# A change to a kernel

A Trainium2 kernel in Tile. Each change is traced through the code before it is run; then its result is given, and at the end why.

## The inputs

The reference program's inputs, by name, type and shape:

~~~text
x: float32 [32, 128, 128]
ctx_1024: float32 [32, 128, 128]
mask_1x1xSxS2_if1: int32 [1, 1, 128, 128]
L0_attn_w_qkv: float32 [384, 128]
L0_attn_w_out: float32 [128, 128]
L0_xattn_Wq: float32 [128, 128]
L0_xattn_bq: float32 [128]
L0_xattn_Wk: float32 [128, 128]
L0_xattn_bk: float32 [128]
L0_xattn_Wv: float32 [128, 128]
L0_xattn_bv: float32 [128]
L0_xattn_Wo: float32 [128, 128]
L0_xattn_bo: float32 [128]
L0_ffn_Wq: float32 [128, 128]
L0_ffn_Wk: float32 [128, 128]
L0_ffn_Wv: float32 [128, 128]
L0_ffn_Wo: float32 [128, 128]
L0_ffn_Wff: float32 [128, 128]
L1_attn_w_qkv: float32 [128, 384]
L1_xattn_Wq: float32 [128, 128]
L1_xattn_bq: float32 [128]
L1_xattn_Wk: float32 [128, 128]
L1_xattn_bk: float32 [128]
L1_xattn_Wv: float32 [128, 128]
L1_xattn_bv: float32 [128]
L1_xattn_Wo: float32 [128, 128]
L1_xattn_bo: float32 [128]
L1_ffn_W_up: float32 [64, 1024]
L1_ffn_A_up: float32 [64, 64, 32]
L1_ffn_B_up: float32 [64, 64, 32]
L1_ffn_scale_up: float32 [1]
L1_ffn_bias_up: float32 [4096]
L1_ffn_W_down: float32 [64, 4096]
L1_ffn_A_down: float32 [64, 32, 64]
L1_ffn_B_down: float32 [64, 32, 64]
L1_ffn_scale_down: float32 [1]
L1_ffn_bias_down: float32 [1024]
L2_attn_w_in: float32 [384, 128]
L2_attn_b_in: float32 [384]
L2_attn_conv_w: float32 [384, 3]
L2_attn_conv_b: float32 [384]
L2_attn_w1: float32 [64, 33]
L2_attn_b1: float32 [64]
L2_attn_w2: float32 [256, 64]
L2_attn_b2: float32 [256]
L2_attn_filt_bias: float32 [2, 128]
L2_attn_filt_decay: float32 [2, 128]
L2_attn_w_out: float32 [128, 128]
L2_attn_b_out: float32 [128]
L2_xattn_W_q: float32 [128, 128]
L2_xattn_b_q: float32 [128]
L2_xattn_W_k: float32 [128, 128]
L2_xattn_b_k: float32 [128]
L2_xattn_W_v: float32 [128, 128]
L2_xattn_b_v: float32 [128]
L2_xattn_W_out: float32 [128, 128]
L2_xattn_b_out: float32 [128]
L2_ffn_W1: float32 [512, 128]
L2_ffn_b1: float32 [512]
L2_ffn_W2: float32 [128, 512]
L2_ffn_b2: float32 [128]
L2_ffn_scale: float32 []
L3_attn_Wq: float32 [128, 1024]
L3_attn_Wk: float32 [128, 1024]
L3_attn_Wv: float32 [128, 1024]
L3_attn_W_pre_th: float32 [16, 16]
L3_attn_W_post_th: float32 [16, 16]
L3_attn_mem_k: float32 [16, 4, 64]
L3_attn_mem_v: float32 [16, 4, 64]
L3_attn_head_scale_params: float32 [1, 16, 1, 1]
L3_attn_Wg: float32 [128, 1024]
L3_attn_bg: float32 [1024]
L3_attn_Wo: float32 [1024, 128]
L3_xattn_wq: float32 [128, 128]
L3_xattn_bq: float32 [128]
L3_xattn_wk: float32 [128, 128]
L3_xattn_bk: float32 [128]
L3_xattn_wv: float32 [128, 128]
L3_xattn_bv: float32 [128]
L3_ffn_Wqkv: float32 [6, 128, 3072]
L3_ffn_q_scale: float32 [6, 64]
L3_ffn_k_scale: float32 [6, 64]
L3_ffn_Wo: float32 [6, 1024, 128]
L3_ffn_ln_g: float32 [6, 128]
L3_ffn_ln_b: float32 [6, 128]
L3_ffn_W1: float32 [6, 128, 682]
L3_ffn_b1: float32 [6, 682]
L3_ffn_W2: float32 [6, 341, 128]
L3_ffn_b2: float32 [6, 128]
~~~

## The kernel

This version passes the check below. Parts that the changes do not touch are left out, as marked.

~~~python
import math
from contextlib import ExitStack
import ml_dtypes
import numpy as np
import concourse.bacc as bacc
import concourse.bass as bass
import concourse.tile as tile
from concourse import mybir
from concourse.bass_utils import run_bass_kernel_spmd
from concourse.masks import make_identity
F32 = mybir.dt.float32
BF16 = mybir.dt.bfloat16
# ... lines 13 to 16 left out
AX = mybir.AxisListType
PSUM = bass.MemoryType.PSUM
DRAM = bass.MemoryType.DRAM
NB = 32
S = 128
# ... lines 22 to 53 left out
def _cols(i):
# ... lines 55 to 62 left out
    for j in range(3):
        rows = slice(j * 128, (j + 1) * 128)
# ... lines 65 to 92 left out
def _constants():
    p = np.arange(128)
    f = np.float32
    bf = ml_dtypes.bfloat16
# ... lines 97 to 101 left out
    small = [
        (p[:, None] % 32 // 8 == np.arange(4)),
        (p[:, None] // 32 == np.arange(4)),
        (p[:, None] // 64 == np.arange(2)),
        (p[:, None] % 32),
        (p[:, None] % 64),
        (p[:, None] // 4 == np.arange(32)),
        (p[:, None] // 2 == np.arange(64)),
        (p[:, None] % 8 == np.arange(8)),
        (p[:, None] == 2 * np.arange(8) + 1),
        (p[:, None] == np.arange(4)),
    ]
    c["small"] = np.concatenate([a.astype(f) for a in small], axis=1)
    c["big"] = np.stack([
        (p[:, None] + p[None, :] == 127),
        (p[:, None] + 1 == p[None, :]),
        (p[None, :] // 8 % 4 == p[:, None] // 32),
        (p[:, None] % 4 == p[None, :] // 32),
        (p[:, None] % 2 == p[None, :] // 64),
    ], axis=1).astype(f)
    q, k = p[:, None], p[None, :]
    causal = np.where(k > q, f(-125.0), f(0.0))
    band = np.where((k > q) | (q > k + 32), f(-1.0e30), f(0.0))
# ... lines 125 to 130 stand in the diff
    fr = t[:, None] * inv[None, :]
    fr = np.concatenate([fr, fr], -1)
    base = ((half + f(0.4 * 64)) / f(1.4 * 64)).astype(f)
    power = (t - 64) / f(16)
    sc = np.power(base[None, :], power[:, None]).astype(f)
    sc = np.concatenate([sc, sc], -1)
    sgn = np.where(np.arange(64) < 32, f(-1), f(1))
    cos, sin = np.cos(fr).astype(f), (np.sin(fr) * sgn).astype(f)
    c["rot"] = np.stack([np.stack([cos * sc, sin * sc], 1), np.stack([cos / sc, sin / sc], 1)], 1).astype(f)
    return {"c_" + n: np.ascontiguousarray(v) for n, v in c.items()}
SMALL = {}
_at = 0
for _n, _w in (("m4", 4), ("r4", 4), ("h2", 2), ("j32", 1), ("j64", 1), ("g32", 32), ("t64", 64), ("a8", 8),
# ... lines 144 to 146 left out
BIG = {n: j for j, n in enumerate(("anti", "shift", "bd", "lup", "ldn"))}
def _layout(i):
    mats, cols, rows = _mats(i), _cols(i), _rows(i)
    a = {
        "x": i["x"], "ctx": i["ctx_1024"],
        "mask": np.asarray(i["mask_1x1xSxS2_if1"]).reshape(128, 128),
        "mats": np.stack(list(mats.values()), axis=1),
        "cols": np.stack(list(cols.values()), axis=1),
        "rows": np.stack(list(rows.values()))[None],
    }
    wu = np.asarray(i["L1_ffn_W_up"]).reshape(64, 8, 128).transpose(2, 1, 0)
    a["wup"] = wu
    wd = np.asarray(i["L1_ffn_W_down"]).reshape(64, 64, 64).transpose(1, 2, 0)
    a["wdn"] = np.concatenate([wd, wd], axis=0)
    bu = np.asarray(i["L1_ffn_bias_up"]).reshape(64, 64)
    a["bup"] = np.concatenate([bu, bu], axis=0)
    a["bdn"] = np.tile(np.asarray(i["L1_ffn_bias_down"]).reshape(8, 128), (16, 1))
    au = np.asarray(i["L1_ffn_A_up"]).reshape(64, 64, 8, 4).transpose(0, 3, 2, 1).reshape(64, 32, 64)
    bu = np.asarray(i["L1_ffn_B_up"]).transpose(0, 2, 1)
    a["tup"] = np.concatenate([au, bu], axis=2).reshape(64 * 32, 128)
    ad = np.asarray(i["L1_ffn_A_down"]).reshape(64, 8, 4, 64).transpose(0, 3, 2, 1).reshape(64, 64, 32)
    bd = np.asarray(i["L1_ffn_B_down"]).transpose(0, 2, 1)
    a["tdn"] = np.concatenate([ad, bd], axis=2).reshape(64 * 64, 64)
    a["fw1"] = np.asarray(i["L2_attn_w1"]).T
    a["fw2"] = np.asarray(i["L2_attn_w2"]).T
    b2 = np.asarray(i["L2_ffn_b2"])
    z = np.zeros((128, 4), b2.dtype)
    z[:, 0] = b2
    a["lb"] = np.stack([np.asarray(i["L2_ffn_b1"]), z.reshape(512)])
    a["aw"] = np.concatenate([np.asarray(i[f"L3_attn_W{n}"]) for n in "qkvg"], axis=1)
    a["awo"] = np.asarray(i["L3_attn_Wo"]).reshape(8, 128, 128).transpose(1, 0, 2)
    a["abg"] = np.asarray(i["L3_attn_bg"]).reshape(1, 1024)
    pre = np.repeat(np.asarray(i["L3_attn_W_pre_th"]).T, 8, axis=0)
# ... lines 180 to 185 stand in the diff
    a["dwo"] = np.asarray(i["L3_ffn_Wo"]).reshape(DEPTH, 8, 128, 128).transpose(0, 2, 1, 3)
    w1 = np.asarray(i["L3_ffn_W1"])
    a["dw1"] = w1
    w2 = np.asarray(i["L3_ffn_W2"])
    w2 = np.concatenate([w2, np.asarray(i["L3_ffn_b2"])[:, None], np.zeros((DEPTH, 384 - 342, 128), w2.dtype)], axis=1)
    a["dw2"] = w2.reshape(DEPTH, 3, 128, 128).transpose(0, 2, 1, 3)
    qs = np.stack([np.asarray(i["L3_ffn_q_scale"]), np.asarray(i["L3_ffn_k_scale"])], axis=1)
    a["dqs"] = np.stack([qs, np.concatenate([qs[..., 32:], qs[..., :32]], -1)], axis=2).reshape(1, DEPTH * 256)
    a.update(_constants())
    return {n: np.ascontiguousarray(v) for n, v in a.items()}, list(mats), list(cols), list(rows)
class General:
    def __init__(self, ctx, tc, i, out, names):
        self.tc, self.nc, self.i, self.out = tc, tc.nc, i, out
        nc = self.nc
        mats, cols, rows = names
        self.mat_at = {n: j for j, n in enumerate(mats)}
        self.col_at = {n: j for j, n in enumerate(cols)}
        self.row_at = {n: j for j, n in enumerate(rows)}
        cp = self.cp = ctx.enter_context(tc.tile_pool(name="const", bufs=1))
        self.X = cp.tile([128, NB, 128], F32, name="X")
# ... lines 206 to 214 left out
        self.rows = load("rows")
        self.big = load("c_big")
        self.ident = cp.tile([128, 128], F32, name="ident")
        make_identity(nc, self.ident)
        self.identh = cp.tile([128, 2, 128], BF16, name="identh")
        nc.vector.tensor_copy(self.identh[:, 0, :], self.ident)
        nc.vector.tensor_scalar(self.identh[:, 1, :], self.ident, 80.0, None, ALU.mult)
# ... lines 222 to 225 left out
        self.mv = cp.tile([128, NB, 2], F32, name="mv")
        self.rstd = cp.tile([128, NB], F32, name="rstd")
    def load_x(self):
        for g in range(4):
            self.nc.sync.dma_start(out=self.X[:, 8 * g:8 * g + 8, :],
                                   in_=self.i["x"][8 * g:8 * g + 8].rearrange("b s d -> s b d"))
    def pools(self, es, pre=""):
        self.sp = es.enter_context(self.tc.tile_pool(name=pre + "small", bufs=4))
        self.ps2 = es.enter_context(self.tc.tile_pool(name=pre + "ps2", bufs=2, space=PSUM))
        self.ps1 = es.enter_context(self.tc.tile_pool(name=pre + "ps1", bufs=4, space=PSUM))
    general = True
    def run(self):
# ... lines 238 to 246 stand in the diff
        if self.general:
            self.l3_ffn()
    def all(self, pre=""):
        with ExitStack() as es:
# ... lines 251 to 257 stand in the diff
    def row(self, n):
        return self.rows[0:1, self.row_at[n], :]
    def sm(self, n):
        a, b = SMALL[n]
        return self.small[:, a:b]
    def bg(self, n):
        return self.big[:, BIG[n], :]
    def p1(self, shape, name="p1"):
        return self.ps1.tile(shape, F32, tag="p1", name=name)
    def p2(self, shape, name="p2"):
        return self.ps2.tile(shape, F32, tag="p2", name=name)
    def mm(self, out, lhsT, rhs, start=True, stop=True):
        self.nc.tensor.matmul(out, lhsT=lhsT, rhs=rhs, start=start, stop=stop)
    def stats(self, src, b):
        st = self.sp.tile([128, 6], F32, tag="bnst", name="bnst")
        self.nc.vector.bn_stats(st, src)
        self.nc.vector.bn_aggr(self.mv[:, b, :], st)
    def rstds(self, lo=0, hi=NB):
        r = self.rstd[:, lo:hi]
        self.nc.scalar.activation(r, self.mv[:, lo:hi, 1], AF.Sqrt, bias=self.eps)
        self.nc.vector.reciprocal(r, r)
    def norm4(self, wk, src, b4, name="xn"):
        xn = wk.tile([128, 4, 128], F32, tag=name, name=name)
        for j in range(4):
            b = 4 * b4 + j
            self.nc.vector.tensor_scalar(xn[:, j, :], src[:, b, :], self.mv[:, b, 0:1],
                                         self.rstd[:, b:b + 1], ALU.subtract, ALU.mult)
        return xn
    def trans4(self, wk, t, name="xnT"):
        p = self.p1([128, 512])
        for j in range(4):
            self.nc.tensor.transpose(p[:, 128 * j:128 * j + 128], t[:, j, :], self.ident)
        o = wk.tile([128, 512], F32, tag=name, name=name)
        self.nc.vector.tensor_copy(o, p)
        return o
    def addx(self, b, y):
        self.nc.vector.tensor_tensor(self.X[:, b, :], self.X[:, b, :], y, ALU.add)
        self.stats(self.X[:, b, :], b)
    def context(self, cx):
        nc = self.nc
        self.ctxT = cx.tile([128, NB * 128], F32, name="ctxT")
        with self.tc.tile_pool(name="ctxin", bufs=2) as wk:
            for g in range(8):
                t = wk.tile([128, 4, 128], F32, tag="ct", name="ct")
                nc.sync.dma_start(out=t, in_=self.i["ctx"][4 * g:4 * g + 4].rearrange("b s d -> s b d"))
                p = self.p1([128, 512])
                for j in range(4):
                    nc.tensor.transpose(p[:, 128 * j:128 * j + 128], t[:, j, :], self.ident)
                nc.scalar.copy(self.ctxT[:, 512 * g:512 * g + 512], p)
    def mha(self, pre, cross, scale, causal=False, mask=None, out=True):
        nc, tc = self.nc, self.tc
        ob = f"{pre}_bo" in self.row_at
        with ExitStack() as es:
            wk = es.enter_context(tc.tile_pool(name=pre, bufs=2))
            one = es.enter_context(tc.tile_pool(name=pre + "1", bufs=1))
# ... lines 313 to 323 left out
            for b4 in range(NB // 4):
# ... lines 325 to 328 left out
                qT = wk.tile([128, 512], F32, tag="qT", name="qT")
# ... lines 330 to 346 left out
                vp = self.p1([128, 512])
# ... lines 348 to 412 left out
    def l0_ffn(self):
        nc, tc = self.nc, self.tc
        scale = 128.0 ** -0.5
        with ExitStack() as es:
            wk = es.enter_context(tc.tile_pool(name="L0f", bufs=2))
            one = es.enter_context(tc.tile_pool(name="L0f1", bufs=1))
            Z = one.tile([128, NB, 128], F32, name="Z")
            ss = one.tile([128, NB], F32, name="ss")
            self.rstds()
            for b4 in range(NB // 4):
# ... lines 423 to 425 left out
                kT = wk.tile([128, 512], F32, tag="kT", name="kT")
# ... lines 427 to 434 left out
                vp = self.p1([128, 512])
# ... lines 436 to 490 left out
        q = wk.tile([128, 128], F32, tag="sq", name="sq")
        self.nc.scalar.activation(q, y, AF.Square, accum_out=out)
    def l2scale(self, ss):
        nc = self.nc
        nc.scalar.activation(ss, ss, AF.Sqrt)
        nc.vector.tensor_scalar(ss, ss, 1e-12, None, ALU.max)
        nc.vector.reciprocal(ss, ss)
# ... lines 498 to 517 left out
        R = wk.tile([128, 2, G, 2], F32, tag="R" + kind, name="R")
# ... lines 519 to 531 left out
    def l1_ffn(self):
        nc, tc, i = self.nc, self.tc, self.i
        with ExitStack() as es:
            wk = es.enter_context(tc.tile_pool(name="L1f", bufs=2))
            one = es.enter_context(tc.tile_pool(name="L1f1", bufs=1))
# ... lines 537 to 645 left out
    def l2_attn(self):
        nc, tc, i = self.nc, self.tc, self.i
        with ExitStack() as es:
            wk = es.enter_context(tc.tile_pool(name="L2a", bufs=2))
            one = es.enter_context(tc.tile_pool(name="L2a1", bufs=1))
            dr = es.enter_context(tc.tile_pool(name="L2ad", bufs=1, space=DRAM))
            flt = dr.tile([2, 128, 256], F32, name="flt")
            with tc.tile_pool(name="L2af", bufs=1) as fp:
# ... lines 654 to 722 left out
            tz = es.enter_context(tc.tile_pool(name="L2at", bufs=3))
            for n, (src, gate, dst) in enumerate(((V, X0, X0), (X0, X1, X1))):
                for c in range(8):
                    T = tz.tile([128, 16, 128], F32, tag="T", name="T")
# ... lines 727 to 742 left out
    def l2_ffn(self):
        nc, tc, i = self.nc, self.tc, self.i
        sc4 = self.col("scale_lora")[0:4]
        with ExitStack() as es:
            wk = es.enter_context(tc.tile_pool(name="L2f", bufs=2))
            one = es.enter_context(tc.tile_pool(name="L2f1", bufs=1))
# ... lines 749 to 796 left out
    def l3_xattn(self):
        nc, tc = self.nc, self.tc
        scale = 128.0 ** -0.5
        with ExitStack() as es:
            wk = es.enter_context(tc.tile_pool(name="L3x", bufs=2))
            self.rstds()
            for b4 in range(NB // 4):
                xnT = self.trans4(wk, self.norm4(wk, self.X, b4))
                kvT = self.ctxT[:, 512 * b4:512 * b4 + 512]
                qp = self.p1([128, 512])
                self.mm(qp, self.mat("L3x_q"), xnT)
                qT = wk.tile([128, 512], F32, tag="qT", name="qT")
                nc.scalar.activation(qT, qp, AF.Identity, bias=self.col("L3x_bq"))
                kp = self.p1([128, 512])
                self.mm(kp, self.mat("L3x_k"), kvT)
                kT = wk.tile([128, 512], F32, tag="kT", name="kT")
                nc.vector.tensor_scalar(kT, kp, self.col("L3x_bk"), None, ALU.add)
                vp = self.p1([128, 4, 128])
                sp = self.p1([128, 4, 128], "sp")
                for j in range(4):
                    c = slice(128 * j, 128 * j + 128)
                    self.mm(vp[:, j, :], kvT[:, c], self.mat("L3x_v"), stop=False)
                    self.mm(vp[:, j, :], self.ones, self.row("L3x_bv"), start=False)
                    self.mm(sp[:, j, :], qT[:, c], kT[:, c])
                v = wk.tile([128, 4, 128], F32, tag="v", name="v")
                nc.scalar.copy(v, vp)
                mx = wk.tile([128, 4], F32, tag="mx", name="mx")
                nc.vector.tensor_reduce(mx, sp, AX.X, ALU.max)
                t = wk.tile([128, 4, 128], F32, tag="t", name="t")
                nc.vector.tensor_tensor(t, sp, mx.unsqueeze(2).to_broadcast([128, 4, 128]), ALU.subtract)
                nc.scalar.activation(t, t, AF.Exp, scale=scale)
                rs = wk.tile([128, 4], F32, tag="rs", name="rs")
                nc.vector.tensor_reduce(rs, t, AX.X, ALU.add)
                nc.vector.reciprocal(rs, rs)
                PT = self.trans4(wk, t, "PT")
                for j in range(4):
                    b = 4 * b4 + j
                    y = self.p1([128, 128], "y")
                    self.mm(y, PT[:, 128 * j:128 * j + 128], v[:, j, :])
                    nc.vector.scalar_tensor_tensor(self.X[:, b, :], y, rs[:, j:j + 1], self.X[:, b, :],
                                                   ALU.mult, ALU.add)
                    self.stats(self.X[:, b, :], b)
    def l3_attn(self):
        nc, tc, i = self.nc, self.tc, self.i
        J = 132
        with ExitStack() as es:
            wk = es.enter_context(tc.tile_pool(name="L3a", bufs=1))
            w2 = es.enter_context(tc.tile_pool(name="L3a2", bufs=2))
            one = es.enter_context(tc.tile_pool(name="L3a1", bufs=1))
            dr = es.enter_context(tc.tile_pool(name="L3ad", bufs=2, space=DRAM))
            aw = one.tile([128, 4, 1024], F32, name="aw")
            nc.sync.dma_start(out=aw, in_=i["aw"].rearrange("d (w e) -> d w e", w=4))
            awo = one.tile([128, 8, 128], F32, name="awo")
# ... lines 850 to 852 left out
            hide = one.tile([128, 16 * J], F32, name="hide")
            nc.sync.dma_start(out=hide, in_=i["c_mem"])
            ath = one.tile([128, 48], F32, name="ath")
# ... lines 856 to 859 left out
            mix1 = one.tile([128, 16, 8], F32, name="mix1")
# ... lines 861 to 863 left out
            mix2 = one.tile([128, 16, 8], F32, name="mix2")
# ... lines 865 to 867 left out
            mk = w2.tile([4, 16, 64], F32, tag="raw", name="mk")
            nc.sync.dma_start(out=mk, in_=i["amk"].rearrange("m (h d) -> m h d", h=16))
            sq = wk.tile([4, 16, 64], F32, tag="sq", name="msq")
            nc.vector.tensor_tensor(sq, mk, mk, ALU.mult)
            ss = w2.tile([4, 16], F32, tag="ss", name="mss")
# ... lines 873 to 886 left out
                    ss = w2.tile([128, 2, 32], F32, tag="ss", name="ss")
                    for e in range(2):
                        x = xnT[:, 256 * pair + 128 * e:256 * pair + 128 * e + 128]
                        raw = w2.tile([128, 32, 64], F32, tag="raw", name="raw")
# ... lines 891 to 894 left out
                            sq = wk.tile([128, 16, 64], F32, tag="sq", name="sq")
# ... lines 896 to 904 left out
    def l3_attn_one(self, b, wk, w2, dr, raw, rn, x, aw, awo, abg, hide, mv, mix1, mix2, kT):
        nc = self.nc
        J = 132
        nc.gpsimd.tensor_tensor(raw, raw, rn.unsqueeze(2).to_broadcast([128, 32, 64]), ALU.mult)
        flat = raw.rearrange("p h d -> p (h d)")
        qT = wk.tile([128, 8, 128], F32, tag="qT", name="qT")
        for w, dst in ((0, qT), (1, kT[:, :, 4:J])):
# ... lines 912 to 917 left out
        dots = wk.tile([128, 8, 2, J], F32, tag="dots", name="dots")
        for c0, n in ((0, 3), (3, 3), (6, 2)):
# ... lines 920 to 926 left out
        scr = dr.tile([128, 16, J], F32, tag="scr", name="scr")
        nc.sync.dma_start(out=scr.rearrange("i g j -> i (g j)"), in_=dots.rearrange("p c e j -> p (c e j)"))
        rows = wk.tile([128, 16, J], F32, tag="rows", name="rows")
# ... lines 930 to 932 left out
        e2 = wk.tile([128, 16, J], F32, tag="e2", name="e2")
        ef = e2.rearrange("p b j -> p (b j)")
        for c0 in (0, 1024, 2048):
# ... lines 936 to 942 left out
        top = w2.tile([128, 9, 8], F32, tag="top", name="top")
        thr = w2.tile([128, 9, 8], F32, tag="thr", name="thr")
        mx = w2.tile([128, 16], F32, tag="mx", name="mx")
        nc.vector.tensor_reduce(mx[:, 0:B0], e2[:, 0:B0, 0:8 * B0 + 4], AX.X, ALU.max)
        for ib in range(B0, 16):
# ... lines 948 to 950 left out
            work = w2.tile([128, J], F32, tag="work", name="work")
            for r in range(7):
                nc.vector.match_replace(out=work[:, 0:n], in_to_replace=m8, in_values=cur, imm_value=-3.4e38)
                cur, m8 = work[:, 0:n], thr[:, ib - B0, :]
                nc.vector.max(m8, cur)
        nc.vector.tensor_copy(mx[:, B0:16], top[:, :, 0])
        ex = wk.tile([128, 16, J], F32, tag="ex", name="ex")
        nc.vector.tensor_tensor(ex, e2, mx.unsqueeze(2).to_broadcast([128, 16, J]), ALU.subtract)
        nc.scalar.activation(ex, ex, AF.Exp)
        kept = e2[:, B0:16, :]
# ... lines 961 to 966 left out
        aT = wk.tile([128, 16, 16, 8], F32, tag="aT", name="aT")
        aM = wk.tile([4, 16, 16, 8], F32, tag="aM", name="aM")
# ... lines 969 to 975 left out
        th = wk.tile([128, 1024], F32, tag="th", name="th")
        vp = self.p2([128, 1024], "vp")
# ... lines 978 to 981 left out
        gp = self.p2([128, 1024], "gp")
# ... lines 983 to 986 left out
        nc.scalar.activation(th, gp, AF.Tanh, scale=0.5)
# ... lines 988 to 1010 left out
    def l3_ffn(self):
        nc, tc, i = self.nc, self.tc, self.i
        with ExitStack() as es:
            one = es.enter_context(tc.tile_pool(name="L3f1", bufs=1))
# ... lines 1015 to 1029 left out
            for l in range(DEPTH):
# ... lines 1031 to 1042 left out
                with tc.tile_pool(name=f"L3fa{l}", bufs=2) as wk:
                    self.band_layer(wk, Z, zs2, va2, wqkv, wo, tab)
                with tc.tile_pool(name=f"L3ff{l}", bufs=2) as wk:
                    self.gated_layer(wk, Z, l, w1, w2)
    def band_layer(self, wk, Z, zs2, va2, wqkv, wo, tab):
        nc = self.nc
        for b4 in range(NB // 4):
# ... lines 1050 to 1055 left out
            for pair in range(2):
                ss = wk.tile([128, 2, 32], F32, tag="ss", name="ss")
                raws = []
                for e in range(2):
                    x = zs[:, 2 * pair + e, :]
                    raw = wk.tile([128, 32, 64], F32, tag="raw", name="raw")
                    for w in range(2):
                        pp = self.p2([128, 16, 64], "qk")
# ... lines 1064 to 1066 left out
                        sq = wk.tile([128, 16, 64], F32, tag="sq", name="sq", bufs=1)
# ... lines 1068 to 1083 left out
    def band_one(self, b, wk, Z, x, raw, rn, va, wqkv, wo):
        nc = self.nc
        nc.gpsimd.tensor_tensor(raw, raw, rn.unsqueeze(2).to_broadcast([128, 32, 64]), ALU.mult)
        flat = raw.rearrange("p h d -> p (h d)")
# ... lines 1088 to 1094 left out
        vp = self.p2([128, 16, 64], "vp")
# ... lines 1096 to 1128 left out
    def gated_layer(self, wk, Z, l, w1, w2):
# ... lines 1130 to 1142 left out
        for b4 in range(NB // 4):
# ... lines 1144 to 1155 left out
            for c in range(3):
                m = min(128, 341 - 128 * c)
                gp = self.p1([128, 512], "gp")
# ... lines 1159 to 1168 left out
            for j in range(4):
                for c, (u, m) in enumerate(us):
# ... lines 1171 to 1173 left out
            nc.vector.tensor_tensor(z, z, y, ALU.add)
            if l == DEPTH - 1:
                x = self.X[:, 4 * b4:4 * b4 + 4, :]
                nc.gpsimd.tensor_tensor(x, x, z, ALU.add)
class Fast(General):
    LOW, HIGH = 1.0e-20, 1.0e25
    general = False
    def __init__(self, *a):
        super().__init__(*a)
        nc, cp = self.nc, self.cp
        self.cert = cp.tile([128, 2, 16], F32, name="cert")
        nc.vector.memset(self.cert, 1.0)
        self.bandT = cp.tile([128, 4, 128], BF16, name="bandT")
        nc.gpsimd.memset(self.bandT, 0.0)
        for sign, base in ((1, 0), (-1, 32)):
            nc.gpsimd.affine_select(out=self.bandT, in_=self.bandT, pattern=[[0, 4], [sign, 128]],
                                    compare_op=ALU.is_ge, fill=-1.0e30, base=base, channel_multiplier=-sign)
        self.bandT = self.bandT.rearrange("p c q -> p (c q)")
        self.ncert = 0
# ... lines 1193 to 1199 stand in the diff
    def look(self, recip):
        for f, op in enumerate((ALU.min, ALU.max)):
            self.nc.vector.tensor_reduce(self.cert[:, f, self.ncert:self.ncert + 1], recip, AX.XY, op)
        self.ncert += 1
    def verdict(self):
        nc = self.nc
        ext = self.cp.tile([128, 2], F32, name="ext")
        nc.vector.tensor_reduce(ext[:, 0:1], self.cert[:, 0, :], AX.X, ALU.min)
        nc.vector.tensor_reduce(ext[:, 1:2], self.cert[:, 1, :], AX.X, ALU.max)
        nc.vector.tensor_scalar(ext[:, 0:1], ext[:, 0:1], 1.0 / self.HIGH, None, ALU.is_ge)
        nc.vector.tensor_scalar(ext[:, 1:2], ext[:, 1:2], 1.0 / self.LOW, None, ALU.is_le)
        good = self.cp.tile([128, 1], F32, name="good")
# ... lines 1212 to 1215 left out
        with self.tc.tile_pool(name="psv", bufs=1, space=PSUM) as ps:
# ... lines 1217 to 1220 left out
    def mha(self, pre, cross, scale, causal=False, mask=None, out=True):
        if self.general:
            return super().mha(pre, cross, scale, causal, mask, out)
        nc, tc = self.nc, self.tc
        ob = f"{pre}_bo" in self.row_at
        with ExitStack() as es:
            wk = es.enter_context(tc.tile_pool(name=pre, bufs=2))
            one = es.enter_context(tc.tile_pool(name=pre + "1", bufs=1))
# ... lines 1229 to 1236 left out
            if mask is not None:
# ... lines 1238 to 1242 left out
                mp = self.p1([128, 128], "mp")
# ... lines 1244 to 1251 left out
            if cross:
# ... lines 1253 to 1255 left out
                tp = self.p1([128, 1], "bv")
# ... lines 1257 to 1264 left out
            for b4 in range(NB // 4):
# ... lines 1266 to 1284 left out
                kT = wk.tile([128, 512], F32, tag="kT", name="kT")
# ... lines 1286 to 1289 left out
                vp = self.p1([128, 512])
# ... lines 1291 to 1298 left out
                for j2 in range(2):
# ... lines 1300 to 1323 left out
                    tp = self.p1([128, 2, 2, 2, 2, 4, 8], "tp")
# ... lines 1325 to 1348 left out
    def rsqrt(self, wk, v, name):
        nc, n = self.nc, v.shape[-1]
        y = wk.tile([128, n], F32, tag="ry" + name, name="ry")
        t = wk.tile([128, n], F32, tag="rt" + name, name="rt")
        yi = y.bitcast(I32)
        nc.vector.tensor_scalar(yi, v.bitcast(I32), 1, None, ALU.logical_shift_right)
        nc.vector.tensor_scalar(yi, yi, -1.0, 1597463007.0, ALU.mult, ALU.add)
        for _ in range(3):
            nc.vector.tensor_tensor(t, y, y, ALU.mult)
            nc.vector.scalar_tensor_tensor(t, t, -0.5, v, ALU.mult, ALU.mult)
            nc.vector.scalar_tensor_tensor(y, t, 1.5, y, ALU.add, ALU.mult)
        return y
    def l3_ffn(self):
# ... lines 1362 to 1364 left out
        N, G = DEPTH * NB, DEPTH * NB // 4
        with ExitStack() as es:
            one = es.enter_context(tc.tile_pool(name="L3f1", bufs=1))
            wt = es.enter_context(tc.tile_pool(name="L3fw", bufs=2))
            wk = es.enter_context(tc.tile_pool(name="L3f", bufs=2))
            p2 = es.enter_context(tc.tile_pool(name="L3fp2", bufs=3, space=PSUM))
# ... lines 1371 to 1373 left out
            def banks(shape, name):
                return p2.tile(shape, F32, tag="b", name=name)
# ... lines 1376 to 1390 left out
            W, S, F = {}, {}, {}
# ... lines 1392 to 1415 left out
            def queries(n):
                wqkv, tab = W[n // NB][0], W[n // NB][4]
                x = zs2[n // 4 % 2][:, n % 4, :]
                raw = wk.tile([128, 32, 64], F32, tag="raw", name="raw", bufs=3)
                ss = wk.tile([128, 32], F32, tag="ss", name="ss")
                for w in range(2):
                    pp = banks([128, 16, 64], "qk")
                    for u in range(2):
                        c = 1024 * w + 512 * u
                        self.mm(pp[:, 8 * u:8 * u + 8, :], x, wqkv[:, c:c + 512])
                    sq = wk.tile([128, 16, 64], F32, tag="sq", name="sq", bufs=1)
                    nc.scalar.activation(sq, pp, AF.Square)
                    r = raw[:, 16 * w:16 * w + 16, :]
                    t = wk.tile([128, 16, 2, 32], F32, tag="rt", name="rt", bufs=1)
                    swap = bass.AP(pp.tensor, pp.offset + 32, [list(pp.ap[0]), [64, 16], [-32, 2], [1, 32]])
                    nc.vector.tensor_tensor(t, swap, tab[:, w, 1, :].rearrange("p (o d) -> p o d", o=2).unsqueeze(1)
                                            .to_broadcast([128, 16, 2, 32]), ALU.mult)
                    nc.vector.tensor_tensor(r, pp, tab[:, w, 0, :].unsqueeze(1).to_broadcast([128, 16, 64]), ALU.mult)
                    nc.gpsimd.tensor_tensor(r, r, t.rearrange("p h o d -> p h (o d)"), ALU.add)
                    nc.vector.tensor_reduce(ss[:, 16 * w:16 * w + 16], sq, AX.X, ALU.add)
                S[n] = {"raw": raw, "ss": ss}
            def scaled(n):
                s = S[n]
                v = wk.tile([128, 32], F32, tag="ssv", name="ssv")
                nc.vector.tensor_scalar(v, s["ss"], 1e-24, None, ALU.max)
                rn = self.rsqrt(wk, v, "s")
                nc.gpsimd.tensor_tensor(s["raw"], s["raw"], rn.unsqueeze(2).to_broadcast([128, 32, 64]), ALU.mult)
            def turned(n):
                s = S[n]
                wqkv = W[n // NB][0]
                flat = s["raw"].rearrange("p h d -> p (h d)")
# ... lines 1447 to 1453 left out
                vp = banks([128, 16, 64], "vp")
# ... lines 1455 to 1459 left out
            def scores(n):
# ... lines 1461 to 1463 left out
                for f in range(2):
# ... lines 1465 to 1473 left out
                    nc.scalar.activation(P.rearrange("p h q -> p (h q)"), sc.rearrange("p e c q -> p (e c q)"), AF.Exp,
                                         scale=8.0)
# ... lines 1476 to 1509 left out
            def ff_norm(g):
# ... lines 1511 to 1516 left out
                mv = wk.tile([128, 4, 2], F32, tag="fmv", name="fmv")
# ... lines 1518 to 1537 left out
            def ff_up(g):
# ... lines 1539 to 1541 left out
                for c in range(3):
                    m = min(128, 341 - 128 * c)
                    gp = bank([128, 512], "gp")
# ... lines 1545 to 1556 left out
            def ff_down(g):
                l = g // 8
                w2, us = W[l][3], F.pop(g)["u"]
                y = bank([128, 4, 128], "fy")
                for j in range(4):
                    for c, u in enumerate(us):
                        m = (128, 128, 86)[c]
                        self.mm(y[:, j, :], u[0:m, 128 * j:128 * j + 128], w2[0:m, c, :], start=c == 0, stop=c == 2)
                b = slice(4 * (g % 8), 4 * (g % 8) + 4)
                z = Z[:, b, :]
                nc.vector.tensor_tensor(z, z, y, ALU.add)
                if l == DEPTH - 1:
                    x = self.X[:, b, :]
                    nc.gpsimd.tensor_tensor(x, x, z, ALU.add)
            weights(0)
            shifted(0)
            for t in range(N + 12):
                for fn, lag in ((projected, 5), (values, 4), (scores, 3), (turned, 2), (scaled, 1), (queries, 0)):
                    n = t - lag
                    if 0 <= n < N:
                        if fn is queries and n % NB == NB - 4 and n // NB + 1 < DEPTH:
                            weights(n // NB + 1)
                        fn(n)
                for fn, lag in ((ff_down, 6 + 3), (ff_up, 6 + 2), (ff_turn, 6 + 1), (ff_norm, 6)):
                    n = t - lag
                    if n >= 0 and n % 4 == 3 and n < N:
# ... lines 1583 to 1588 stand in the diff
    nc = tc.nc
    k = Fast(ctx, tc, i, out, names)
    k.all()
    bad = k.verdict()
    with tc.If(nc.values_load(bad, min_val=0, max_val=1) > 0):
        k.general = True
        k.load_x()
        General.all(k, "g")
    for g in range(4):
        nc.sync.dma_start(out=out[8 * g:8 * g + 8].rearrange("b s d -> s b d"), in_=k.X[:, 8 * g:8 * g + 8, :])
def kernel(**inputs):
    nc = bacc.Bacc("TRN2", target_bir_lowering=False, num_devices=1)
    arrays, *names = _layout({n: np.asarray(v) for n, v in inputs.items()})
    aps = {n: nc.dram_tensor(f"in_{n}", a.shape, mybir.dt.from_np(a.dtype), kind="ExternalInput").ap()
           for n, a in arrays.items()}
    out = nc.dram_tensor("out_x", (NB, S, D), F32, kind="ExternalOutput").ap()
    with tile.TileContext(nc) as tc, ExitStack() as ctx:
# ... lines 1606 to 1608 left out
~~~

## The check

Each version is built for the chip and then run in the instruction-level simulator with its race detector on. The run must end, and the outputs must be finite and agree with the reference within bounds. A version can fail by a data race, a semaphore race, a deadlock, NaN or inf, wrong values, a read of memory that it has not written, or a refusal by the build. The simulator fills memory that was never written with NaN and refuses most reads of bytes that still belong to an earlier tile. Tile gives a tile its slot at its first write; tiles of one tag take their slots in the order in which the code first writes them, while other ready work may be reordered; a deadlock over slots is found when the kernel is built.

## Change 1, to the kernel above

~~~diff
--- before.py
+++ after.py
@@ -125,6 +125,15 @@
     c["half"] = np.concatenate([np.tile(causal, (1, 4)), np.tile(band, (1, 4))], axis=1).astype(bf)
     a, ib, j = (p % 8)[:, None, None], np.arange(16)[None, :, None], np.arange(132)[None, None, :]
     c["mem"] = np.where(8 * ib + a < j - 4, f(FMASK), f(0.0)).reshape(128, 16 * 132)
+    hide = np.full((128, 1360), -1.0e30, f)
+    for ib in range(16):
+        w = 32 * (ib // 4) + 36
+        at = (0, 144, 416, 832)[ib // 4] + (ib % 4) * w
+        hide[:, at:at + w] = np.where((8 * ib + p % 8)[:, None] < np.arange(w)[None] - 4, f(-1.0e30), f(0.0))
+    c["hide"] = hide.astype(bf)
+    c["hide2"] = 2 * c["hide"][:, 348:1096].astype(f)
+    c["pick"] = np.where(p[:, None] % 8 + 5 == np.arange(16), f(-1), f(0))
+    c["own"] = (p[:, None] // 8 == np.arange(16)).astype(f)
     half = np.arange(0, 64, 2, dtype=f)
     inv = (f(1.0) / np.power(f(10000.0), half / f(64))).astype(f)
     t = p.astype(f)
@@ -180,6 +189,9 @@
     post = np.repeat(np.asarray(i["L3_attn_W_post_th"]).T, 8, axis=0)
     hs = np.broadcast_to(np.asarray(i["L3_attn_head_scale_params"]).reshape(1, 16), (128, 16))
     a["ath"] = np.concatenate([pre, post, hs], axis=1)
+    a["abgT"] = np.asarray(i["L3_attn_bg"]).reshape(8, 128).T
+    mv = np.asarray(i["L3_attn_mem_v"]).transpose(1, 0, 2).reshape(4, 1024)
+    a["amvr"] = np.tile(np.concatenate([mv, np.zeros_like(mv)]), (16, 1))
     a["amk"] = np.asarray(i["L3_attn_mem_k"]).transpose(1, 0, 2).reshape(4, 1024)
     a["amv"] = np.asarray(i["L3_attn_mem_v"]).transpose(1, 0, 2).reshape(4, 1024)
     a["dqkv"] = i["L3_ffn_Wqkv"]
@@ -238,9 +250,7 @@
         for b in range(NB):
             self.stats(self.X[:, b, :], b)
         with self.tc.tile_pool(name="ctxT", bufs=1) as cx:
-            self.mats = cx.tile([128, len(self.mat_at), 128], F32, name="mats")
-            for part in (slice(0, 8), slice(8, None)):
-                self.nc.scalar.dma_start(out=self.mats[:, part, :], in_=self.i["mats"][:, part, :])
+            self.some_mats(cx, 0, len(self.mat_at))
             self.context(cx)
             for s in STAGES:
                 getattr(self, s)()
@@ -251,7 +261,13 @@
             self.pools(es, pre)
             self.run()
     def mat(self, n):
-        return self.mats[:, self.mat_at[n], :]
+        return self.mats[:, self.mat_at[n] - self.mat_lo, :]
+    def some_mats(self, cx, lo, hi):
+        self.mat_lo = lo
+        self.mats = cx.tile([128, hi - lo, 128], F32, name="mats")
+        for a, b in ((0, min(8, hi - lo)), (8, hi - lo)):
+            if b > a:
+                self.nc.scalar.dma_start(out=self.mats[:, a:b, :], in_=self.i["mats"][:, lo + a:lo + b, :])
     def col(self, n):
         j = self.col_at[n]
         return self.cols[:, j:j + 1]
@@ -1193,7 +1209,18 @@
     def all(self):
         with ExitStack() as es:
             self.pools(es)
-            self.run()
+            for b in range(NB):
+                self.stats(self.X[:, b, :], b)
+            with self.tc.tile_pool(name="ctxT", bufs=1) as cx:
+                self.some_mats(cx, 0, self.mat_at["L3x_q"])
+                self.context(cx)
+                for s in STAGES[:-2]:
+                    getattr(self, s)()
+            self.l3_attn()
+            with self.tc.tile_pool(name="ctxT2", bufs=1) as cx:
+                self.some_mats(cx, self.mat_at["L3x_q"], len(self.mat_at))
+                self.context(cx)
+                self.l3_xattn()
         with ExitStack() as es:
             self.sp = es.enter_context(self.tc.tile_pool(name="small2", bufs=4))
             self.l3_ffn()
@@ -1583,6 +1610,251 @@
                         fn(n // 4)
                 if t % 4 == 3 and t + 1 < N:
                     shifted((t + 1) // 4)
+    WID = (36, 68, 100, 132)
+    AT = [sum((36, 68, 100, 132)[:q]) * 4 for q in range(4)]
+    PAT = (0, 144, 416, 832)
+    def l3_attn(self):
+        if self.general:
+            return super().l3_attn()
+        nc, tc, i = self.nc, self.tc, self.i
+        J, WID, AT, PAT = 132, self.WID, self.AT, self.PAT
+        with ExitStack() as es:
+            wk = es.enter_context(tc.tile_pool(name="L3a", bufs=2))
+            one = es.enter_context(tc.tile_pool(name="L3a1", bufs=1))
+            dr = es.enter_context(tc.tile_pool(name="L3ad", bufs=2, space=DRAM))
+            aw = one.tile([128, 4, 1024], F32, name="aw")
+            nc.sync.dma_start(out=aw, in_=i["aw"].rearrange("d (w e) -> d w e", w=4))
+            awo = one.tile([128, 8, 128], F32, name="awo")
+            nc.sync.dma_start(out=awo, in_=i["awo"])
+            hb = one.tile([128, 8], F32, name="hb")
+            nc.sync.dma_start(out=hb, in_=i["abgT"])
+            nc.vector.tensor_scalar(hb, hb, 0.5, None, ALU.mult)
+            hide = one.tile([128, 1360], BF16, name="hide")
+            nc.sync.dma_start(out=hide, in_=i["c_hide"])
+            hide2 = one.tile([128, 748], F32, name="hide2")
+            nc.sync.dma_start(out=hide2, in_=i["c_hide2"])
+            pick = one.tile([128, 16], F32, name="pick")
+            nc.sync.dma_start(out=pick, in_=i["c_pick"])
+            own = one.tile([128, 16], F32, name="own")
+            nc.sync.dma_start(out=own, in_=i["c_own"])
+            mvr = one.tile([128, 1024], F32, name="mvr")
+            nc.sync.dma_start(out=mvr, in_=i["amvr"])
+            ath = one.tile([128, 48], F32, name="ath")
+            nc.sync.dma_start(out=ath, in_=i["ath"])
+            a8 = self.sm("a8").unsqueeze(1).to_broadcast([128, 16, 8])
+            mix1 = one.tile([128, 16, 8], F32, name="mix1")
+            nc.vector.scalar_tensor_tensor(mix1, ath[:, 0:16].unsqueeze(2).to_broadcast([128, 16, 8]), 10.0, a8,
+                                           ALU.mult, ALU.mult)
+            nc.vector.scalar_tensor_tensor(ath[:, 16:32], ath[:, 16:32], 0.5, ath[:, 32:48], ALU.mult, ALU.mult)
+            mix2 = one.tile([128, 16, 8], F32, name="mix2")
+            nc.vector.tensor_tensor(mix2, ath[:, 16:32].unsqueeze(2).to_broadcast([128, 16, 8]), a8, ALU.mult)
+            mix1, mix2 = (m.rearrange("p h a -> p (h a)") for m in (mix1, mix2))
+            kT2 = [one.tile([128, 8, J], F32, name=f"kT{j}") for j in range(2)]
+            mk = wk.tile([4, 16, 64], F32, tag="raw", name="mk")
+            nc.sync.dma_start(out=mk, in_=i["amk"].rearrange("m (h d) -> m h d", h=16))
+            sq = wk.tile([4, 16, 64], F32, tag="sq", name="msq", bufs=1)
+            nc.vector.tensor_tensor(sq, mk, mk, ALU.mult)
+            ss = wk.tile([4, 16], F32, tag="mss", name="mss", bufs=1)
+            nc.vector.tensor_reduce(ss, sq, AX.X, ALU.add)
+            self.l2scale(ss)
+            nc.vector.tensor_tensor(mk, mk, ss.unsqueeze(2).to_broadcast([4, 16, 64]), ALU.mult)
+            p = self.p1([128, 8, 4])
+            mkf = mk.rearrange("m h d -> m (h d)")
+            for c in range(8):
+                nc.tensor.transpose(p[:, c, :], mkf[:, 128 * c:128 * c + 128], self.ident[0:4, 0:4])
+            for k in kT2:
+                nc.vector.tensor_copy(k[:, :, 0:4], p)
+            aT2 = [one.tile([128, 16, 16, 8], F32, name=f"aT{j}") for j in range(2)]
+            exm2 = [one.tile([128, 16, 8], F32, name=f"exm{j}") for j in range(2)]
+            t16_2 = [one.tile([128, 7, 16], F32, name=f"t16{j}") for j in range(2)]
+            for j in range(2):
+                nc.gpsimd.memset(aT2[j], 0.0)
+                nc.gpsimd.memset(exm2[j], 0.0)
+                nc.gpsimd.memset(t16_2[j], 3.0e38)
+            den = one.tile([128, NB, 16], F32, name="den")
+            self.rstds()
+            X, S = {}, {}
+            def seg(t, ib, lo, n, at=PAT):
+                q = ib // 4
+                a = at[q] + (ib % 4) * WID[q] + lo
+                return t[:, a:a + n]
+            def four(t, q, lo, n, at=PAT):
+                return t[:, at[q]:at[q] + 4 * WID[q]].rearrange("p (b j) -> p b j", b=4)[:, :, lo:lo + n]
+            def normed(g):
+                X[g] = self.trans4(wk, self.norm4(wk, self.X, g))
+            def queries(n):
+                x = X[n // 4][:, 128 * (n % 4):128 * (n % 4) + 128]
+                raw = wk.tile([128, 32, 64], F32, tag="raw", name="raw")
+                ss = wk.tile([128, 32], F32, tag="ss", name="ss")
+                for w in range(2):
+                    pp = self.p2([128, 16, 64], "qk")
+                    for u in range(2):
+                        self.mm(pp[:, 8 * u:8 * u + 8, :], x, aw[:, w, 512 * u:512 * u + 512])
+                    sq = wk.tile([128, 16, 64], F32, tag="sq", name="sq", bufs=1)
+                    nc.scalar.activation(sq, pp, AF.Square)
+                    nc.scalar.copy(raw[:, 16 * w:16 * w + 16, :], pp)
+                    nc.vector.tensor_reduce(ss[:, 16 * w:16 * w + 16], sq, AX.X, ALU.add)
+                nc.vector.tensor_scalar(ss, ss, 1e-24, None, ALU.max)
+                rn = self.rsqrt(wk, ss, "s")
+                nc.gpsimd.tensor_tensor(raw, raw, rn.unsqueeze(2).to_broadcast([128, 32, 64]), ALU.mult)
+                S[n] = {"raw": raw}
+            def dots(n):
+                flat = S[n]["raw"].rearrange("p h d -> p (h d)")
+                qT = wk.tile([128, 8, 128], F32, tag="qT", name="qT", bufs=1)
+                kT = kT2[n % 2]
+                for w, dst in ((0, qT), (1, kT[:, :, 4:J])):
+                    for u in range(2):
+                        p = self.p1([128, 4, 128])
+                        for c in range(4):
+                            o = 1024 * w + 512 * u + 128 * c
+                            nc.tensor.transpose(p[:, c, :], flat[:, o:o + 128], self.ident)
+                        nc.scalar.copy(dst[:, 4 * u:4 * u + 4, :], p)
+                d = wk.tile([128, 8, 2, J], F32, tag="dots", name="dots", bufs=1)
+                for c0, m in ((0, 3), (3, 3), (6, 2)):
+                    p = self.p2([128, 2, 512], "dp")
+                    for c in range(m):
+                        for e in range(2):
+                            r = slice(64 * e, 64 * e + 64)
+                            self.mm(p[:, e, J * c:J * c + J], qT[r, c0 + c, :], kT[r, c0 + c, :])
+                    nc.scalar.copy(d[:, c0:c0 + m].rearrange("p c e j -> p e c j"),
+                                   p[:, :, 0:J * m].rearrange("p e (c j) -> p e c j", j=J))
+                scr = dr.tile([16, 8, 1344], F32, tag="scr", name="scr")
+                g = d.rearrange("p c e j -> p (c e) j")
+                for ib in range(16):
+                    a = AT[ib // 4] + (ib % 4) * WID[ib // 4]
+                    nc.sync.dma_start(out=scr[:, :, a:a + WID[ib // 4]].rearrange("g a j -> a g j"),
+                                      in_=g[8 * ib:8 * ib + 8, :, 0:WID[ib // 4]])
+                rows = wk.tile([128, 1344], F32, tag="rows", name="rows")
+                nc.sync.dma_start(out=rows, in_=scr.rearrange("g a j -> (g a) j"))
+                S[n] = {"rows": rows}
+            def mixed(n):
+                s = S[n]
+                rows = s["rows"]
+                e2 = wk.tile([128, 1360], F32, tag="e2", name="e2")
+                ex = wk.tile([128, 1360], F32, tag="ex", name="ex", bufs=3)
+                for u, parts in enumerate((((0, 0, 416), (416, 0, 400)), ((816, 0, 264), (1080, 0, 264)))):
+                    p = self.p2([128, 2, 512], "mp")
+                    for v, (at, _, m) in enumerate(parts):
+                        w = 416 if u == 0 else 264
+                        h = (416 * v if u == 0 else 832 + 264 * v)
+                        self.mm(p[:, v, 0:w], self.identh[:, 0, :], hide[:, h:h + w], stop=False)
+                        self.mm(p[:, v, 0:m], mix1, rows[:, at:at + m], start=False)
+                    w = 416 if u == 0 else 264
+                    dst = slice(0, 832) if u == 0 else slice(832, 1360)
+                    nc.scalar.activation(ex[:, dst].rearrange("p (v j) -> p v j", v=2), p[:, :, 0:w], AF.Exp)
+                    nc.scalar.copy(e2[:, dst].rearrange("p (v j) -> p v j", v=2), p[:, :, 0:w])
+                neg = wk.tile([128, 748], F32, tag="neg", name="neg")
+                nc.gpsimd.tensor_tensor(neg, hide2, e2[:, 348:1096], ALU.subtract)
+                s.update(e2=e2, ex=ex, neg=neg)
+            def ranked(n):
+                s = S[n]
+                t16 = t16_2[n % 2]
+                top = wk.tile([128, 2, 8], F32, tag="top", name="top")
+                thr = wk.tile([128, 7], F32, tag="thr", name="thr")
+                for ib in range(7, 14):
+                    m = 8 * ib + 12
+                    a = PAT[ib // 4] + (ib % 4) * WID[ib // 4] - 348
+                    cur = s["neg"][:, a:a + m]
+                    R = ib - 6
+                    for r in range(R):
+                        at = 8 * ((R - r) % 2)
+                        nc.vector.max(t16[:, ib - 7, at:at + 8], cur)
+                        if r < R - 1:
+                            nc.vector.match_replace(out=cur, in_to_replace=t16[:, ib - 7, at:at + 8], in_values=cur,
+                                                    imm_value=-3.4e38)
+                for ib in (14, 15):
+                    cur = seg(s["e2"], ib, 0, 8 * ib + 12)
+                    work = wk.tile([128, J], F32, tag="work", name="work")
+                    for r in range(8):
+                        nc.vector.max(top[:, ib - 14, :], cur)
+                        if r < 7:
+                            nc.vector.match_replace(out=work[:, 0:8 * ib + 12], in_to_replace=top[:, ib - 14, :],
+                                                    in_values=cur, imm_value=-3.4e38)
+                            cur = work[:, 0:8 * ib + 12]
+                sel = wk.tile([128, 7, 16], F32, tag="sel", name="sel")
+                nc.vector.tensor_tensor(sel, t16, pick.unsqueeze(1).to_broadcast([128, 7, 16]), ALU.mult)
+                nc.vector.tensor_reduce(thr, sel, AX.X, ALU.add)
+                s.update(thr=thr, top=top)
+            def kept(n):
+                s = S[n]
+                e2, ex, d = s["e2"], s["ex"], den[:, n, :]
+                for q, m in ((0, 4), (1, 3)):
+                    nc.vector.tensor_reduce(d[:, 4 * q:4 * q + m], four(ex, q, 0, WID[q])[:, 0:m], AX.X, ALU.add)
+                for ib in range(7, 16):
+                    m = 8 * ib + 12
+                    t = s["thr"][:, ib - 7:ib - 6] if ib < 14 else s["top"][:, ib - 14, 7:8]
+                    nc.vector.scalar_tensor_tensor(seg(ex, ib, 0, m), seg(e2, ib, 0, m), t, seg(ex, ib, 0, m),
+                                                   ALU.is_ge, ALU.mult, accum_out=d[:, ib:ib + 1])
+                nc.vector.reciprocal(d, d)
+                for q in range(4):
+                    for o, lo, m in ((exm2[n % 2][:, 4 * q:4 * q + 4, 0:4], 0, 4),
+                                     (four(ex, q, 4, WID[q] - 4), 4, WID[q] - 4)):
+                        nc.gpsimd.tensor_tensor(o, four(ex, q, lo, m),
+                                                d[:, 4 * q:4 * q + 4].unsqueeze(2).to_broadcast([128, 4, m]), ALU.mult)
+            def spread(n):
+                s = S[n]
+                ex, aT = s["ex"], aT2[n % 2]
+                p = self.p1([128, 128], "am")
+                self.mm(p, exm2[n % 2].rearrange("p b m -> p (b m)"), mix2)
+                am = wk.tile([128, 16, 8], F32, tag="am", name="am", bufs=1)
+                nc.scalar.copy(am, p.rearrange("p (h a) -> p h a", h=16))
+                aM = wk.tile([128, 16, 16, 8], F32, tag="aM", name="aM", bufs=1)
+                nc.gpsimd.tensor_tensor(aM, am.unsqueeze(2).to_broadcast([128, 16, 16, 8]),
+                                        own.unsqueeze(1).unsqueeze(3).to_broadcast([128, 16, 16, 8]), ALU.mult)
+                for q in range(4):
+                    m = 32 * q + 32
+                    p = self.p1([128, 4, 16, 8], "tp")
+                    for v in range(4):
+                        self.mm(p[0:m, v].rearrange("p h a -> p (h a)"), seg(ex, 4 * q + v, 4, m), mix2)
+                    nc.scalar.copy(aT[0:m, :, 4 * q:4 * q + 4, :].rearrange("p h b a -> p b h a"), p[0:m])
+                v = wk.tile([128, 1024], F32, tag="v", name="v")
+                vp = self.p2([128, 1024], "vp")
+                for u in range(2):
+                    c = slice(512 * u, 512 * u + 512)
+                    self.mm(vp[:, c], X[n // 4][:, 128 * (n % 4):128 * (n % 4) + 128], aw[:, 2, c])
+                nc.scalar.copy(v, vp)
+                s.update(aM=aM, v=v)
+            def gates(m):
+                th = wk.tile([128, 8, 256], F32, tag="th", name="th", bufs=1)
+                x = X[m // 2][:, 256 * (m % 2):256 * (m % 2) + 256]
+                for c2 in range(4):
+                    p = self.p1([128, 2, 256], "gp")
+                    for c in range(2):
+                        k = 128 * (2 * c2 + c)
+                        self.mm(p[:, c, :], aw[:, 3, k:k + 128], x)
+                    for c in range(2):
+                        nc.scalar.activation(th[:, 2 * c2 + c, :], p[:, c, :], AF.Tanh, scale=0.5,
+                                             bias=hb[:, 2 * c2 + c:2 * c2 + c + 1])
+                T[m] = th
+            def outputs(n):
+                s = S.pop(n)
+                aT, aM, v = aT2[n % 2], s["aM"], s["v"]
+                op = self.p2([128, 8, 128], "op")
+                for c in range(8):
+                    for k, (w, a) in enumerate(((v, aT), (mvr, aM))):
+                        for e in range(2):
+                            h = 2 * c + e
+                            self.mm(op[64 * e:64 * e + 64, c, :], w[:, 64 * h:64 * h + 64],
+                                    a[:, h].rearrange("p b a -> p (b a)"), start=k == 0, stop=k == 1)
+                o = wk.tile([128, 8, 128], F32, tag="o", name="o", bufs=1)
+                nc.vector.scalar_tensor_tensor(o, T[n // 2][:, :, 128 * (n % 2):128 * (n % 2) + 128], 1.0, op,
+                                               ALU.add, ALU.mult)
+                y = self.p1([128, 128], "y")
+                for c in range(8):
+                    self.mm(y, o[:, c, :], awo[:, c, :], start=c == 0, stop=c == 7)
+                self.addx(n, y)
+            T = {}
+            normed(0)
+            for t in range(NB + 5):
+                if t % 4 == 3 and t + 1 < NB:
+                    normed((t + 1) // 4)
+                for fn, lag in ((mixed, 2), (outputs, 5), (spread, 4), (kept, 3), (dots, 1), (queries, 0), (ranked, 2)):
+                    n = t - lag
+                    if 0 <= n < NB:
+                        if fn is spread and n % 2 == 0:
+                            gates(n // 2)
+                        fn(n)
+            self.look(den)
 STAGES = ("l0_attn", "l0_xattn", "l0_ffn", "l1_attn", "l1_xattn", "l1_ffn", "l2_attn", "l2_xattn", "l2_ffn",
           "l3_attn", "l3_xattn")
 def tile_decoder(ctx, tc, i, out, names):
~~~

### Trace

1. The diff, hunk by hunk.
- `_constants`: adds `hide` [128, 1360] bf16, `hide2` (columns 348:1096, doubled), `pick`, `own`.
- `_layout`: adds `abgT` [128, 8] and `amvr` [128, 1024].
- `General.run`, `mat`, `some_mats`: `mats` is loaded as a range with offset `mat_lo`.
- `Fast.all`: pool `ctxT` closes before `l3_attn`; `ctxT2` loads the `L3x` matrices and reloads the context.
- `Fast.l3_attn`: new pools `L3a` (bufs 2), `L3a1`, DRAM `L3ad`; PSUM tags `p1` (four one-bank slots) and `p2` (two two-bank slots); seven pipelined stages.

2. `some_mats`. `mat(n)` subtracts `mat_lo`, which each call sets before use. The fast `l3_attn` calls no `self.mat`. The order of names in `_mats` is left out, so whether `L3x_q` opens the last group cannot be read.

3. Layouts. `AT` is 0, 144, 416, 816 (total 1344); `PAT` is 0, 144, 416, 832 (total 1360). Does `mixed` map one onto the other?
- u=0, v=0: `hide[0:416]`, `rows[0:416]`.
- u=0, v=1: `hide[416:832]`, `rows[416:816]`; the 16 gap columns keep -1e30.
- u=1: `hide[832:1096]`, `[1096:1360]` against `rows[816:1080]`, `[1080:1344]`.
Each `v` has its own bank, and the first matmul writes all `w` columns that are read. In `dots`, sixteen DMAs cover all 1344 columns of `scr`, eight partitions each, and `(g a)` merges since 8 × 1344 is the `g` step.

4. SBUF. The Trainium skill, "SBUF — State Buffer", gives about 208 KiB (212992 bytes) usable per partition. Bytes per partition:
- `L3a1`: aw 16384, awo 4096, hide 2720, hide2 3008, mvr 4096, mix 1024, kT 8448, aT 16384, exm 1024, t16 896, den 2048, small tiles 352: 60480.
- `L3a`: raw 16384, sq 4096, xn 4096, xnT 4096, qT 4096, dots 8448, rows 10752, e2 10880, ex 16320, neg 6016, work 1088, sel 896, am 512, aM 8192, v 8192, th 8192, o 4096, small about 1100: about 117450.
- Printed constants: X 16384, big 2560, ident and identh 1024, bandT 1024, mv, rstd, cert 512: 21504.
The sum is near 199400, about 13 KiB under the limit. `rows`, `cols` and others have unprinted sizes; the printed part fits.

5. Slot lifetimes. A trip runs `normed`, `mixed(t-2)`, `outputs(t-5)`, `gates` and `spread(t-4)`, `kept(t-3)`, `dots(t-1)`, `queries(t)`, `ranked(t-2)`.
- `raw`: written at n, last read at n+1; two slots suffice. `mk` dies in the preamble.
- `ex`: written n+2, last read n+4; `mixed(n+2)` runs first at that trip, three live, `bufs=3`.
- `e2`: n+2 to n+3, two live. `aM`, `v`: `outputs(n)` precedes `spread(n+1)`.
- `th`: `gates(m+1)` at t=2m+6 follows `outputs(2m+1)` at the same trip.
- `aT2[n % 2]` is rewritten at n+6, read at n+5.

6. Tag `xnT`, `bufs=2`. `X[0]` is written before the loop, `X[1]` at t=3, `X[2]` at t=7 as the first work of that trip. Who still reads `X[0]`? `spread(3)` reads `X[n // 4]` with n=3, and runs at t=3+4=7, after `normed(2)` in code order. `gates(1)` at t=6 is earlier. `X[1]` is read by `queries(7)` at t=7 and up to `spread(7)` at t=11. So the copy `tensor_copy(o, p)` for `X[2]` needs the slot of `X[0]`, which frees only after the `vp` matmuls of `spread(3)`.

7. Is that a cycle? Those matmuls write `vp`, tag `p2`. The `p2` tiles ahead of it at t=7 are two `mp` of `mixed(5)` and `op` of `outputs(2)`. `mp` is read by ScalarE into `ex` and `e2`. `ex(5)` takes the slot of `ex(2)`, freed by `spread(2)` at t=6; `e2(5)` takes that of `e2(3)`, freed by `kept(3)` at t=6. `op` is read into `o`, whose predecessor was freed by `outputs(1)`. None of this needs `X[2]`, so `vp` obtains a slot once the scheduler moves this ready work ahead of the blocked copy. The blocked copy holds one `p1` slot; three remain for `y`, `am`, `tp`. The copy waits for one trip's work only, and the same holds at t=11 up to t=27. `X[2]` is first read at t=8. The cycle does not close, provided other tags are reordered past the waiting copy.

8. PSUM groups in `outputs`. For c=0: (k=0, e=0) starts on partitions 0:64, (k=0, e=1) starts on 64:128, then both k=1 matmuls add. The Trainium skill, "PSUM — Partial Sum Buffer", says a starting matmul clears the bits of its bank only on the quadrants it writes. The e=1 start therefore touches quadrants 2 and 3 and leaves the e=0 group intact. c=1 starts after c=0 has stopped, and only bits clear. These are column tiles of K=128. In `dots`, the row tiles 0:64 and 64:128 write `p[:, 0]` and `p[:, 1]`, separate banks, 396 columns at most.

9. First reads. `aT2`, `exm2`, `t16_2` are set by `memset`; `spread` fills `aT[0:m]` and the rest stay zero. `kT[:, :, 0:4]` is written for both tiles. `den[:, n]` gets columns 0:7 by reduction and 7:16 by `accum_out`. `work[:, 0:m]` is written before it is read. `tp` is read on `p[0:m]` only.

10. Threshold. Row i=8·ib+a has i+5 visible entries. `neg` is -2e30+1e30 = -1e30 on hidden entries and -e2 on visible ones. Keeping 64 drops i-59, so the threshold is ascending rank i-58; for ib=7 that is a-2. R=1 writes columns 8:16 with ranks 1..8; `pick` takes column a+5, rank a-2 for a≥3. For a<3 columns 5..7 hold 3e38, giving thr=-3e38, which keeps all. `sel` has one nonzero term, since 3e38 × 0 is 0. For ib=8, R=2: r=0 writes 0:8, r=1 writes 8:16; column a+5 is rank a+6 = 64+a-58. ib=9: r=1 at 0 (ranks 9..16), r=2 at 8; column a+5 is rank a+14, which agrees. ib=14, 15 take the 64th largest in eight rounds, matching `range(7)` plus one in the general path.

11. Columns between 8·ib+12 and `WID` hold exp(-1e30)=0. The unshifted exp has scores of ten times mixed cosines; an overflow depends on the weights, and `look(den)` is meant to send that case to the general path. Whether `cert`, with 16 columns, has one spare is not printed.

12. Gate and operands. `tanh(0.5·g + 0.5·bg) + 1` with the 0.5 folded into `mix2` is the sigmoid. `aM` at partition (b, m) is kept where `own` matches block b; `amvr` has zeros for m≥4. GpSimd operands are all SBUF, with `am` copied out of PSUM first; each VectorE instruction takes at most one PSUM input. The `mp` group mixes a bf16 and an fp32 matmul into fp32 PSUM; the Trainium skill does not say whether the builder objects, so this stays open.

13. Weighing. No printed line yields a certain fault. The riskiest access is the read of `X[0]` in `spread(3)` with `xnT` at two slots; it closes because `vp = self.p2([128, 1024], "vp")` waits on nothing that needs `X[2]`. A slot deadlock at build is the first possible failure, then SBUF space from unprinted tiles. The version is expected to pass.

Verdict before the run: it passes the check (chance of passing: 57 in 100).

### Result

The version passed the check. It also gave the right result on a Trainium2 chip.

## Why change 1 passed

A near version read memory that it had not written, or went out of bounds:

~~~text
RuntimeError: Attempt to read data for sbuf tensor mv_85 (id: 16) accessed memory that's uninitialized
~~~

From that version to this one:

~~~diff
--- before.py
+++ after.py
@@ -1210,4 +1210,6 @@
         with ExitStack() as es:
             self.pools(es)
+            for b in range(NB):
+                self.stats(self.X[:, b, :], b)
             with self.tc.tile_pool(name="ctxT", bufs=1) as cx:
                 self.some_mats(cx, 0, self.mat_at["L3x_q"])
~~~

The easiest place to break is the rewritten `Fast.all`. It drops `self.run()` and inlines its body, and `run` opens with `for b in range(NB): self.stats(self.X[:, b, :], b)`. In the printed code `self.mv` is written only by `bn_aggr(self.mv[:, b, :], st)` inside `stats`. It is read by `rstds` as `self.mv[:, lo:hi, 1]` and by `norm4` as `self.mv[:, b, 0:1]`. Later calls of `stats`, such as those from `addx` and from `l3_xattn`, come after a stage has already normalised `X`. The first stage therefore depends on the opening loop, which fills all 32 columns. This version copies that loop into `Fast.all`, after `self.pools(es)` has created the pool that `stats` uses.

The near version lacks exactly those two lines, and its message reports a read of uninitialized memory in `mv_85`. That tensor is `self.mv`, the tile named `mv`: apart from the scratch tile `bnst`, the two lines write nothing else, and adding them removes the fault. The message names no instruction and the body of `l0_attn` is not printed, so the first reader cannot be named. In the earlier kernel `self.run()` supplied the writes. The rule comes from the code and the message: bytes are written before their first read.

The PSUM groups in `outputs` hold by the Trainium skill, "PSUM — Partial Sum Buffer": a starting matmul clears bits only on the quadrants it writes, so the e=1 start on partitions 64:128 spares the e=0 group.

The trace in hindsight. The forecast was right, but the trace missed the line that the near version tests: step 1 lists `Fast.all` without the `stats` loop, and step 9 never asks who writes `self.mv`. Steps 6 and 7 carried the forecast; `vp` is one tile in one two-bank slot of `p2`, and the tiles ahead of it are freed without `X[2]`.

Step 4 counts padded sizes without saying so: "hide2 3008" is 748 × 4 = 2992 rounded up to a multiple of 32 bytes, "neg 6016" is twice that, and "work 1088" is twice 528 rounded up to 544. Step 5, "rewritten at n+6, read at n+5", holds.

Steps 2, 4 and 11 rested on left-out lines. The pass settles the `xnT` deadlock, SBUF space and the mixed bf16 and fp32 group in `mp`. The overflow fallback was not run, as far as shown.

To carry over. When an override replaces a call such as `self.run()` by an inlined copy of its body, list every write in the old body, here the `stats` loop that fills `self.mv`, and find each one in the new code ahead of its first reader.
